# A change to a kernel

A Trainium2 kernel in Tile. Each change is traced through the code before it is run; then its result is given, and at the end why.

## The inputs

From the reference program:

~~~python
kernel_name = 'mk_xattn_ffn_d4_seqx_r4_9437e5'
~~~

The reference program's inputs, by name, type and shape:

~~~text
x: float32 [16, 256, 256]
ctx_1024: float32 [16, 256, 256]
mask_BxS2_ik0: int32 [16, 256]
L0_xattn_Wq: float32 [256, 256]
L0_xattn_Wk: float32 [256, 256]
L0_xattn_Wv: float32 [256, 256]
L0_ffn_Wg: float32 [8, 256]
L0_ffn_ln_scale: float32 [8, 256]
L0_ffn_ln_bias: float32 [8, 256]
L0_ffn_W1: float32 [8, 256, 64]
L0_ffn_b1: float32 [8, 64]
L0_ffn_W2: float32 [8, 64, 256]
L0_ffn_b2: float32 [8, 256]
L1_xattn_w_q: float32 [256, 256]
L1_xattn_w_kv: float32 [256, 512]
L1_xattn_w_proj: float32 [256, 256]
L1_xattn_b_proj: float32 [256]
L1_xattn_g_x: float32 [256]
L1_xattn_b_x: float32 [256]
L1_xattn_g_kv: float32 [256]
L1_xattn_b_kv: float32 [256]
L1_ffn_Wg: float32 [256, 16]
L1_ffn_W1: float32 [16, 256, 1024]
L1_ffn_A1: float32 [16, 256, 16]
L1_ffn_B1: float32 [16, 16, 1024]
L1_ffn_W2: float32 [16, 1024, 256]
L1_ffn_A2: float32 [16, 1024, 16]
L1_ffn_B2: float32 [16, 16, 256]
L2_xattn_Wq: float32 [256, 256]
L2_xattn_bq: float32 [256]
L2_xattn_Wk: float32 [256, 256]
L2_xattn_bk: float32 [256]
L2_xattn_Wv: float32 [256, 256]
L2_xattn_bv: float32 [256]
L2_xattn_Wo: float32 [256, 256]
L2_xattn_bo: float32 [256]
L2_ffn_ln1_w: float32 [256]
L2_ffn_c_attn_w: float32 [256, 768]
L2_ffn_c_proj_w: float32 [256, 256]
L2_ffn_ln2_w: float32 [256]
L2_ffn_router_w: float32 [256, 8]
L2_ffn_w1: float32 [256, 4096]
L2_ffn_w2: float32 [4096, 256]
L3_xattn_g1: float32 [256]
L3_xattn_b1: float32 [256]
L3_xattn_g2: float32 [256]
L3_xattn_b2: float32 [256]
L3_xattn_Wq: float32 [256, 512]
L3_xattn_Wkv: float32 [256, 1024]
L3_xattn_Wout: float32 [512, 256]
L3_xattn_bout: float32 [256]
L3_ffn_weight: float32 [256, 256]
L3_ffn_bias: float32 [256]
~~~

## The kernel

This version passes the check below. Parts that the changes do not touch are left out, as marked.

~~~python
from contextlib import ExitStack, contextmanager
import ml_dtypes
import numpy as np
import concourse.bass as bass
import concourse.tile as tile
from concourse import bass_isa, mybir
F32 = mybir.dt.float32
BF16 = mybir.dt.bfloat16
BF = ml_dtypes.bfloat16
I32 = mybir.dt.int32
U32 = mybir.dt.uint32
AF = mybir.ActivationFunctionType
# ... lines 13 to 16 left out
P = 128
B = 16
S = 256
D = 256
NI = S // P
NC = D // P
# ... lines 23 to 36 left out
class Stack:
# ... lines 38 to 48 left out
    def side(self, n=10**6, keep=0):
        for _ in range(min(n, len(self.sides) - keep)):
            self.sides.pop(0)()
    def side_sums(self):
        if self.ps_side is not None:
            return self.tile(self.ps_side, [P, 2, S], "side")
        pool, tag = self.ps_spare
        return self.tile(pool, [P, 2, NI, S], tag)[:, 0]
    def name(self, what):
        self.uid += 1
        return f"{what}_{self.uid}"
    @contextmanager
    def psum(self, big, out, one):
        with ExitStack() as ctx:
            pool = lambda name, bufs: ctx.enter_context(
                self.tc.tile_pool(name=self.name(name), bufs=bufs, space=bass.MemoryType.PSUM)
# ... lines 65 to 67 left out
    def tile(self, pool, shape, tag, dtype=F32):
        return pool.tile(shape, dtype, tag=tag, name=self.name(tag))
# ... lines 70 to 98 left out
    def loaded(self, key, shape, dtype=F32):
        t = self.tile(self.keep, shape, key, dtype)
        self.nc.scalar.dma_start(t, self.a[key])
        return t
    def load_rows(self, first, behind):
        nc = self.nc
        for b in range(first, behind):
            t = self.tile(self.keep, [P, NI, D], f"x{b}")
            nc.sync.dma_start(t, self.a["x"][b].rearrange("(i p) d -> p i d", p=P))
            self.x.append(t)
    def context(self, pool, b):
        t = self.tile(pool, [P, NI, D], "ctx")
        self.nc.sync.dma_start(t, self.a["ctx_1024"][b].rearrange("(i p) d -> p i d", p=P))
        return t
    def column(self, pool, key, n):
        t = self.tile(pool, [P, n], key)
        self.nc.sync.dma_start(t, self.a[key])
        return t
    def row(self, pool, key, n=D):
        t = self.tile(pool, [1, n], key)
        self.nc.sync.dma_start(t, self.a[key])
        return t
    def row_all(self, pool, key, n=D):
        t = self.tile(pool, [P, n], key)
        self.nc.sync.dma_start(t, self.a[key].partition_broadcast(P))
        return t
    def matrix(self, pool, src, tag, n):
        t = self.tile(pool, [P, src.shape[0] // P, n], tag)
        self.nc.sync.dma_start(t, src.rearrange("(c p) n -> p c n", p=P))
        return t
    def mean_var(self, pool, src, tag):
# ... lines 130 to 132 left out
        for i in range(NI):
            nc.vector.bn_stats(st[:, i, :], src[:, i, :])
# ... lines 135 to 147 left out
    def centred(self, pool, src, mv, r, tag):
        t = self.tile(pool, [P, NI, D], tag)
        self.centre(t, src, mv, r)
        return t
    def centre(self, into, src, mv, r):
        for i in range(NI):
            self.nc.vector.tensor_scalar(
                into[:, i, :], src[:, i, :], mv[:, i, 0:1], r[:, i : i + 1], ALU.subtract, ALU.mult
            )
    def transposed(self, src, dst, scale=None, shift=None, ps=None):
# ... lines 158 to 160 left out
        for c in range(NC):
            for i in range(NI):
                nc.tensor.transpose(
                    ps[:, c, i * P : (i + 1) * P], src[:, i, c * P : (c + 1) * P], self.ident
# ... lines 165 to 215 left out
    def attention16(self, plan, *, after=None, **how):
# ... lines 217 to 219 left out
        with ExitStack() as ctx:
            pool = lambda name, bufs: ctx.enter_context(
                tc.tile_pool(name=self.name(name), bufs=bufs, reuse_waits="tile")
            )
            self.att1, self.att, self.att3 = pool("a1", 1), pool("a2", 2), pool("a3", 3)
# ... lines 225 to 229 left out
            with tc.manual_schedule(engines=ALL):
# ... lines 231 to 239 left out
                at = lambda b: work[b] if 0 <= b < B else None
                lags = [lag for step in plan for _, lag in step]
                for it in range(-max(lags), B - min(lags)):
                    if self.ready and self.ready.asked <= it + 4 < B:
                        self.fetches += self.ready.fetched(it + 4)
                    for s in range(8):
                        self.scores(at(it), at(it + 1), s)
# ... lines 247 to 251 left out
                        for piece, lag in plan[s]:
                            if piece == "chores":
                                for _ in range(min(3, len(self.chores)) if it >= 0 else 0):
                                    self.chores.pop(0)()
                            elif at(it + lag):
                                getattr(self, "do_" + piece.rstrip("0123"))(at(it + lag), *map(int, piece[len(piece.rstrip("0123")):]))
                        if at(it + 1) or at(it - 2):
                            for jobs in [self.fetches or self.puts] + ([self.puts] if s in (1, 3) else []):
                                if jobs:
                                    if at(it + 1):
                                        self.in_step(at(it + 1), s)
# ... lines 263 to 289 left out
    def do_results(self, w):
        if self.ready:
            if "results" not in w:
                w["results"] = self.ready.combine(w["b"])
            for _ in range(3):
# ... lines 295 to 313 left out
    def do_q(self, w, t=None):
# ... lines 315 to 320 left out
        ps = self.half(w, "psq", how["wq"], w["xT"], t)
# ... lines 322 to 334 left out
    def do_k(self, w, t):
        nc, how = self.nc, self.how
        ps = self.half(w, "psk", how["wk"], w["cT"], t)
# ... lines 338 to 344 left out
    def half(self, w, key, m, src, t):
        if t == 0:
            w[key] = self.tile(self.ps_1, [P, 2, S], "ps1")
        for c in range(NC):
            self.nc.tensor.matmul(
                w[key][:, t, :], m[:, c, t * P : (t + 1) * P], src[:, c, :], start=c == 0, stop=c == NC - 1
            )
        return w[key]
    def half_of_rows(self, w, key, src, m, i):
        if i == 0:
            w[key] = self.tile(self.ps_1, [P, NI, D], "ps1")
        for c in range(NC):
            self.nc.tensor.matmul(
                w[key][:, i, :], src[:, c, i * P : (i + 1) * P], m[:, c, :], start=c == 0, stop=c == NC - 1
            )
        return w[key]
    def do_v(self, w, i):
        nc, how = self.nc, self.how
        ps = self.half_of_rows(w, "psv", w["cT"], how["wv"], i)
# ... lines 364 to 367 left out
        into, part = v[:, :, :, 0:16], heads(ps)
        if how.get("relu"):
            nc.scalar.activation(into, part, AF.Relu)
        else:
            nc.scalar.copy(into, part)
    def scores(self, we, wm, s):
        nc, causal, masked, scale = self.nc, self.is_causal, self.masked, self.how["scale"]
        t, e, jj = s // 4, s // 2 % 2, s % 2
        rows = lambda j: slice(32 * j, 32 * j + (32 if e else 16))
        group = lambda j: slice(32 * j, 32 * j + 32)
# ... lines 378 to 381 left out
        for i in range(NI):
            at = slice(i * P, (i + 1) * P)
            for u in range(2):
                if we:
# ... lines 386 to 388 left out
                    nc.tensor.matmul(
                        pe[:, u, i, lo:S], k[rows(j), t, at], q[rows(j), t, lo:S], start=True, stop=False
                    )
                if wm:
# ... lines 393 to 395 left out
                    nc.tensor.matmul(
                        pm[:, u, i, 0:hi], q[rows(j), t, at], k[rows(j), t, 0:hi], start=True,
                        stop=not (causal or masked),
                    )
                if we:
                    j = 2 * jj + u
                    sel = self.sel[:, e, :] if not masked else we["fill"][:, e, at]
# ... lines 403 to 411 left out
            if wm and causal:
                for g in range(4):
                    for u in range(2):
                        rows_of = group(2 * (1 - jj) + u)
                        nc.tensor.matmul(
                            pm[:, u, i, at], self.parts[rows_of, g], self.causal[rows_of, g], start=False, stop=g == 3
# ... lines 418 to 433 left out
        if wm:
            into = wm["max"][:, t, :, 2 * (1 - jj) : 2 * (1 - jj) + 2, e, 0].rearrange("p i u -> p u i")
            if causal:
                for i in range(NI):
                    nc.vector.tensor_reduce(
                        into[:, :, i], pm[:, :, i, 0 : (i + 1) * P], AX.X, ALU.max, negate=True
                    )
            else:
                nc.vector.tensor_reduce(into, pm, AX.X, ALU.max, negate=True)
# ... lines 443 to 453 left out
        ps = self.tile(self.ps_1, [P, S], "ps1", BF16)
# ... lines 455 to 477 left out
    def do_quotients(self, w, t):
        nc = self.nc
        if t == 0:
            w["o"] = self.tile(self.att1, [P, NI, D], "o")
        ps = self.tile(self.ps_1, [P, NI, 2, P], "ps1")
# ... lines 483 to 485 left out
        ps = ps.rearrange("p i e (j r) -> p i (e j) r", r=32)
# ... lines 487 to 505 left out
        ps = self.half_of_rows(w, "pso", w["oT"], self.how["wo"], i)
# ... lines 507 to 509 left out
    def weights16(self, name, out=True):
        keys = ("wq", "wk", "wv") + (("wo",) if out else ())
        return {k: self.matrix(self.aw, self.a[name + k], k, D) for k in keys}
# ... lines 513 to 522 left out
    def attention64(self, *, after, **how):
        nc, tc = self.nc, self.tc
        self.how, self.after = how, after
        plan = [[(p[:-2], int(p[-2:])) for p in step.split()] for step in self.PLAN64]
        with ExitStack() as ctx:
            pool = lambda name, bufs, **kw: ctx.enter_context(
                tc.tile_pool(name=self.name(name), bufs=bufs, reuse_waits="tile", **kw)
            )
            space = dict(space=bass.MemoryType.PSUM)
            self.att1, self.att, self.pTs = pool("a1", 1), pool("a2", 2), pool("a4", 4)
            self.ps_m, self.ps_t, self.ps_1 = pool("ps_m", 2, **space), pool("ps_t", 1, **space), pool("ps_1", 3, **space)
            with tc.manual_schedule(engines=ALL):
                work = [{"b": b, "P": {}, "PT": {}, "oT": None} for b in range(B)]
                at = lambda b: work[b] if 0 <= b < B else None
                self.ps_spare, self.v_free = (self.ps_m, "psm"), (2,)
                self.ready.standing(self.att1)
                for it in range(-3, B + 3):
                    if self.ready.asked <= it + 3 < B:
                        self.fetches += self.ready.fetched(it + 3)
                    for s in range(8):
                        self.side(2 if it < 0 else 10**6)
                        for piece, lag in plan[s]:
                            name = piece.rstrip("0123")
                            if piece == "chores":
                                for _ in range(min(3, len(self.chores))):
# ... lines 548 to 551 left out
                            elif at(it + lag):
                                getattr(self, name + "64")(at(it + lag), *map(int, piece[len(name) :]))
# ... lines 554 to 569 left out
    def results64(self, w):
        if "results" not in w:
            w["results"] = self.ready.combine(w["b"])
        for _ in range(2):
# ... lines 574 to 584 left out
    def half64(self, m, src, t):
        ps = self.tile(self.ps_1, [P, 2, S], "ps1")
        for u in range(2):
            for c in range(NC):
                self.nc.tensor.matmul(
                    ps[:, u, :], m[:, c, (2 * t + u) * P : (2 * t + u + 1) * P], src[:, c, :],
# ... lines 591 to 598 left out
    def scores64(self, w, t):
        q, k = w["q"], w["k"]
        pm = w["pm", t] = self.tile(self.ps_m, [P, 2, NI, S], "psm")
        for i in range(NI):
            for u in range(2):
                rows = slice(HD * u, HD * u + HD)
# ... lines 605 to 610 left out
        p, pm = self.tile(self.pTs, [P, 2, NI, S], "P"), w.pop(("pm", t))
# ... lines 612 to 628 left out
        ps = self.tile(self.ps_t, [P, NI, S], "pst")
# ... lines 630 to 646 left out
    def p64(self, w, i):
        nc, xs, wo = self.nc, self.x[w["b"]][:, i, :], self.how["wo"]
        ps = self.tile(self.ps_1, [P, D], "ps1")
# ... lines 650 to 652 left out
    def weights64(self, pool):
        return {k: self.tile(pool, [P, 4 if k == "wo" else NC, D if k == "wo" else HN * HD], k) for k in ("wq", "wk", "wv", "wo")}
# ... lines 655 to 658 left out
    def layer0(self):
        nc, tc, a = self.nc, self.tc, self.a
        with ExitStack() as ctx:
            own = ctx.enter_context(tc.tile_pool(name="l0", bufs=1))
            w = self.weights16("L0_", out=False)
            r = Routed(self, own, e=8, k=1, run=8, hidden=64, gate="L0_wg", tag="L0")
            t = {}
            def weights(one):
                t["w1"] = self.tile(one, [P, NC, 8, 64], "w1")
                for c in range(NC):
                    nc.sync.dma_start(t["w1"][:, c], a["L0_w1"][:, c * P : (c + 1) * P, :].rearrange("e p h -> p e h"))
                for key in ("ls", "lb"):
                    t[key] = self.tile(one, [P, NC, 8], key)
                    nc.sync.dma_start(t[key], a["L0_" + key].rearrange("(c p) e -> p c e", p=P))
                t["b1"] = self.tile(one, [64, 8], "b1")
                nc.sync.dma_start(t["b1"], a["L0_b1"])
                nc.sync.dma_start(r.w2[0:64], a["L0_w2"].rearrange("e h d -> h e d"))
                nc.sync.dma_start(r.w2[64:65], a["L0_b2"])
            def scaled(one):
                both = self.tile(one, [P, 8, NC * 64 + 1], "w1b")
                nc.vector.memset(both, 0.0)
                for c in range(NC):
                    nc.vector.tensor_tensor(
                        both[:, :, c * 64 : (c + 1) * 64], t["w1"][:, c], bcast(t["ls"][:, c], 2, 64), ALU.mult
                    )
                ps = self.tile(self.ps_1, [64, 8], "ps1")
                for e in range(8):
                    for c in range(NC):
                        nc.tensor.matmul(
                            ps[:, e : e + 1], t["w1"][:, c, e, :], t["lb"][:, c, e : e + 1],
                            start=c == 0, stop=c == NC - 1,
                        )
                nc.vector.tensor_tensor(both[0:64, :, NC * 64], ps, t["b1"], ALU.add)
                nc.sync.dma_start(r.w1.rearrange("(e p) n -> p e n", p=P), both)
            def after(b, rows):
                mv = self.mean_var(self.att, rows, "i")
                rs = self.rstd(self.att, mv, "i", True)
                yield
                xn = self.centred(self.att, rows, mv, rs, "rn")
                yield
                yield from r.route(self.att, b, xn)
            self.begin1()
            with tc.tile_pool(name="l0w", bufs=1) as one:
                load = lambda first: lambda: self.load_rows(first, min(first + 4, B))
                clear, *zeros = r.clear(one)
                self.chores += [load(4), r.constants, clear, r.begin, lambda: weights(one), load(8)]
                self.chores += [load(12), self.load1, *zeros]
                for n, fill in enumerate(self.ahead1.fills()):
                    self.chores.insert(8 + 2 * n, fill)
                self.chores.insert(10, lambda: scaled(one))
                self.attention16("L0", relu=True, scale=0.25, after=after, later=self.ahead1, rows=lambda: self.load_rows(1, 4), **w)
            self.next_weights = {k: self.matrix(self.aw, a["L1_" + k], k, D) for k in ("wq", "wo")}
            with self.low_rank1():
                r.experts(AF.Gelu, head=(14, 10), each=1, keep=10, sides=True)
    def begin1(self):
        self.held1 = ExitStack()
        self.right = lambda name, bufs, held=self.held1: held.enter_context(
            self.tc.tile_pool(name=name, bufs=bufs, side="right")
        )
        one, a = self.right("l1a", 1), self.a
        w = {k: self.tile(one, [P, NC, D], k) for k in ("wk", "wv")}
        scale, shift = self.tile(one, [P, 2], "gkv"), self.tile(one, [P, 2], "bkv")
        def load1():
            for k in ("wk", "wv"):
                self.nc.sync.dma_start(w[k], a["L1_" + k].rearrange("(c p) n -> p c n", p=P))
            self.nc.sync.dma_start(scale, a["L1_gkv"])
            self.nc.sync.dma_start(shift, a["L1_bkv"])
        self.load1 = load1
        self.ahead1 = Ahead(self, self.right, "L1", **w, norm=True, scale=scale, shift=shift, masked=True)
    @contextmanager
    def low_rank1(self):
        nc, a = self.nc, self.a
        own = self.right("l1", 1)
        r = self.routed1 = Routed(self, own, e=16, k=4, run=4, hidden=1024, gate="L1_wg", tag="L1")
        with ExitStack() as held:
            lora = self.right("lora", 3, held)
            def load(e):
                def go():
                    nc.sync.dma_start(r.w2[:, e], a["L1_w2"][e].rearrange("(f p) d -> p f d", p=P))
                return go
            def low_rank(e, half):
# ... lines 740 to 770 stand in the diff
            pieces.insert(6, r.begin)
            sums = [low_rank(e, half) for e in range(4) for half in range(2)]
            self.sides += [sums[0][0], sums[1][0]]
            for n, (_, first, second) in enumerate(sums):
                if n % 2 == 0:
                    self.sides.append(load(n // 2))
                self.sides += [*pieces[:2], *(read for read, *_ in sums[n + 2 : n + 3]), first, second]
                del pieces[:2]
            self.sides += pieces
            yield
    def layer1(self):
        r, w = self.routed1, self.next_weights
        with self.held1:
            self.held2 = ExitStack()
            pool = lambda name, bufs: self.held2.enter_context(self.tc.tile_pool(name=name, bufs=bufs))
            one = pool("l2x", 1)
            kv = {k: self.matrix(self.aw, self.a["L2_" + k], k, D) for k in ("wk", "wv")}
            self.ahead2 = Ahead(
                self, pool, "L2", **kv, k_add=self.column(one, "L2_bk", 2), v_add=self.row_all(one, "L2_bv")
            )
            with self.tc.tile_pool(name="l1x", bufs=1) as own:
                col = lambda key: self.column(own, key, 2)
                def after(b, rows):
                    mv = self.mean_var(self.att, rows, "i")
                    rs = self.rstd(self.att, mv, "i")
                    yield
                    xn = self.centred(self.att, rows, mv, rs, "rn")
                    yield
                    yield from r.route(self.att, b, xn)
                self.attention16(
                    "L1", scale=0.25, q_twice=True, q_scale=col("L1_gx"), q_shift=col("L1_bx"), masked=True,
                    o_add=self.row_all(own, "L1_bo"), after=after, ahead=self.ahead1, later=self.ahead2, **w,
                )
            w = self.next_weights = {k: self.matrix(self.aw, self.a["L2_" + k], k, D) for k in ("wq", "wo")}
            r.experts(AF.Gelu_apprx_tanh, head=(8, 4), sides=True)
    def layer2_attention(self):
        w = self.next_weights
        with self.held2, self.tc.tile_pool(name="l2a", bufs=1) as own:
            self.attention16(
                "L2", scale=0.25, q_add=self.column(own, "L2_bq", 2), o_add=self.row_all(own, "L2_bo"),
                ahead=self.ahead2, banks=(3, 1, 1), **w,
            )
    def layer2_ffn(self, loads, w3):
        nc, tc, a = self.nc, self.tc, self.a
        with ExitStack() as ctx:
            own = ctx.enter_context(tc.tile_pool(name="l2", bufs=1))
            w = self.weights16("L2f_")
            ln1 = self.column(own, "L2f_ln1", 2)
            r = Routed(
                self, own, e=8, k=2, run=8, hidden=512, gate="L2f_wg", tag="L2", scale=self.column(own, "L2f_ln2", 2),
                w1=a["L2f_w1"],
            )
            def load(e):
                def go():
                    at = slice(e * 512, e * 512 + 512)
                    nc.sync.dma_start(r.w2[:, e], a["L2f_w2"][at, :].rearrange("(f p) d -> p f d", p=P))
                return go
            self.chores += [r.constants, *(load(e) for e in range(3)), r.begin, *(load(e) for e in range(3, 8)), *loads]
            def after(b, rows):
                mv = self.mean_var(self.att, rows, "i")
                rs = self.rstd(self.att, mv, "i")
                yield
                xn = self.centred(self.att, rows, mv, rs, "rn")
                nc.gpsimd.tensor_tensor(self.x[b], self.x[b], rows, ALU.add)
                yield
                yield from r.route(self.att, b, xn)
            self.held3 = ExitStack()
            pool = lambda name, bufs: self.held3.enter_context(self.tc.tile_pool(name=name, bufs=bufs, side="right"))
            one = pool("l3x", 1)
            col = lambda key: self.column(one, key, 2)
            self.ahead3 = Ahead(
                self, pool, "L3", wk=w3["wk"], wv=w3["wv"], norm=True, scale=col("L3_g2"), shift=col("L3_b2"),
            )
            self.attention16(
                "L2f", own=True, causal=True, scale=0.25, q_twice=True, q_scale=ln1, inner=True, after=after,
                later=self.ahead3, **w
            )
            r.experts(AF.Gelu, head=(12, 7), each=1, keep=24, sides=True)
    def layer3_attention(self, w):
        nc, a = self.nc, self.a
        with self.held3, self.tc.tile_pool(name="l3", bufs=1) as own:
            col = lambda key: self.column(own, key, 2)
# ... lines 853 to 869 left out
    def fp8_scale(self, pool, sums, amax, tag):
        nc = self.nc
        row = self.tile(sums, [P, 2, S], "ps1")[0:1, 0, 0:P]
# ... lines 873 to 880 left out
    def fp8_rounded(self, pool, src, s, s20, dst, n):
        nc = self.nc
        t, big = self.tile(pool, [P, NC, n], "t8"), self.tile(pool, [P, NC, n], "big8")
        nc.scalar.activation(big, src, AF.Copy, scale=s20)
        nc.scalar.activation(t, src, AF.Copy, scale=s)
# ... lines 886 to 890 left out
    def layer3(self, out, w):
        nc, tc = self.nc, self.tc
        with ExitStack() as ctx:
# ... lines 894 to 896 left out
            wt, bias = self.tile(one, [P, NC, D], "w"), self.tile(one, [3, D], "bias")
# ... lines 898 to 900 left out
            wq = self.tile(one, [P, NC, D], "wq8", BF16)
            def scaled(sums, values, tag):
                n = values.shape[-1]
                ps = self.tile(sums, [P, 2, S], "ps1")[:, 0, 0:n]
# ... lines 905 to 911 left out
            def rounded():
# ... lines 913 to 919 left out
                self.fp8_rounded(one, wt, both[:, 0:1], both[:, 1:2], wq, D)
# ... lines 921 to 925 left out
            sums, ps_1 = (ctx.enter_context(tc.tile_pool(name=n, bufs=b, **space)) for n, b in (("pss", 2), ("psq", 4)))
            with tc.manual_schedule(engines=ALL):
                x_max = self.tile(one, [P, 1], "x_max")
                nc.vector.tensor_reduce(x_max, self.x_maxes, AX.X, ALU.max)
                s, inv = self.fp8_scale(one, sums, x_max, "x")
# ... lines 931 to 935 left out
                three = scaled(sums, three, "x")
                nc.vector.tensor_scalar(bias, bias, three[0:3, 0:1], ws[0:3, 0:1], ALU.mult, ALU.mult)
                bias3 = self.tile(one, [3, D], "bias3", BF16)
                for n in range(3):
                    part = self.tile(one, [3, D], f"part{n}", BF16)
# ... lines 941 to 943 left out
                    at = self.ident[0:3, n : n + 1]
                    if n == 0:
                        nc.vector.tensor_scalar(bias3, part, at, None, ALU.mult)
                    else:
                        nc.vector.scalar_tensor_tensor(bias3, part, at, bias3, ALU.mult, ALU.add)
# ... lines 949 to 953 left out
                for b in range(B):
                    ps = self.tile(ps_1, [P, NI, D], "psq")
# ... lines 956 to 963 left out
                    o = self.tile(two, [P, NI, D], "o16", BF16)
# ... lines 965 to 967 left out
    def run(self, out):
        self.load_rows(0, 1)
        self.constants()
        self.sent = self.tile(self.dram, [8 * Routed.region, D], "sent")
        self.results = self.tile(self.dram, [Routed.most * P, D], "results")
# ... lines 973 to 975 left out
        with self.tc.tile_pool(name="l3w", bufs=1) as pool:
# ... lines 977 to 979 left out
class Ahead:
    def __init__(self, stack, pool, name, *, wk, wv, norm=False, scale=None, shift=None, k_add=None, v_add=None, masked=False):
        s = self.s = stack
        self.one, self.two, self.four = (pool(what, n) for what, n in (("ahead1", 1), ("ahead2", 2), ("ahead4", 4 if norm else 3)))
# ... lines 984 to 1046 left out
    def turn(self, w):
        w["cT"] = self.s.tile(self.two, [P, NC, S], "cT")
        self.s.transposed(w["ctx"], w["cT"], self.scale, self.shift, self.s.side_sums())
    def keys(self, w, h):
# ... lines 1051 to 1054 left out
        ps = s.side_sums()
# ... lines 1056 to 1070 left out
    def values(self, w):
        s, nc = self.s, self.s.nc
        ps = s.side_sums()
# ... lines 1074 to 1080 left out
        into, part = v[:, :, :, 0:16], heads(ps)
        if self.v_add is not None:
            nc.vector.tensor_tensor(into, part, heads(bcast(self.v_add, 1, NI)), ALU.add)
        else:
            nc.scalar.copy(into, part)
        (nc.scalar if self.v_add is None else nc.sync).dma_start(self.v[w["b"]], v)
    def values64(self, w, i):
        s, nc = self.s, self.s.nc
        v = w["v"] = w.get("v", s.vs[s.v_free[w["b"] % len(s.v_free)]].rearrange("p i h d -> p i (h d)"))
        ps = s.side_sums().rearrange("p u n -> p (u n)")
# ... lines 1091 to 1095 left out
class Routed:
    rows = B * S
    region = rows + P
    most = 132
    def __init__(self, stack, pool, *, e, k, run, hidden, gate, tag, scale=None, w1=None):
# ... lines 1101 to 1106 left out
        self.tiles = self.rows * k * run // e // P + (run - 1 if self.by_choice else 0)
# ... lines 1108 to 1115 left out
        if self.small:
            self.w2 = tile([hidden + 1, run, D], "rw2")
        else:
            self.w2 = tile([P, run, self.nf, D], "rw2")
        self.wg = tile([P, NC, e], "rwg")
        self.c, self.todo = {}, [(self.wg, s.a[gate].rearrange("(c p) e -> p c e", p=P))]
        def load(key, shape, dtype=F32, part=None):
            t = self.c[key] = tile(shape, key, dtype)
            src = s.a[f"{key}_{tag}"] if f"{key}_{tag}" in s.a else s.a[key]
            self.todo.append((t, src if part is None else src[:, 0:part]))
# ... lines 1126 to 1142 left out
    def constants(self):
        for t, src in self.todo:
            self.nc.sync.dma_start(t, src)
    def begin(self):
        self.nc.vector.tensor_copy(self.next, self.c["c_base"])
    def clear(self, pool):
        z = self.s.tile(pool, [P, 4, D], "zeros")
        into = self.s.results.rearrange("(p r) d -> p r d", p=P)
# ... lines 1151 to 1154 left out
        def some(r):
            return lambda: [self.nc.sync.dma_start(into[:, r + n : r + n + 4, :], z) for n in (0, 4) if r + n < self.most]
        return [first, *(some(r) for r in range(0, self.most, 8))]
    def route(self, pool, b, xn):
# ... lines 1159 to 1188 left out
        here = slice(NI * b, NI * (b + 1))
# ... lines 1190 to 1195 left out
        ps = s.tile(s.ps_1, [P, 3, run], "ps1")
# ... lines 1197 to 1216 left out
        def put(i, j):
            def go():
# ... lines 1219 to 1223 left out
                if self.scatters:
                    s.tc.declare_no_dep(go, group=self.group, reason="each row has a place of its own")
# ... lines 1226 to 1246 left out
    def ends(self, pool):
# ... lines 1248 to 1250 left out
        rows, whole = tile([P, run], "rows"), tile([P, run], "whole", I32)
# ... lines 1252 to 1256 left out
        sums, end = tile([P, run, run], "sums"), tile([P, run], "end")
        tt(sums, bcast(n, 1, run), c["c_upto"], ALU.mult)
        nc.vector.tensor_reduce(end, sums, AX.X, ALU.add)
# ... lines 1260 to 1269 left out
        expert, before, most = tile("expert"), tile("before"), tile("most")
# ... lines 1271 to 1285 left out
    def indices(self, pool, rows, n, end):
# ... lines 1287 to 1289 left out
        shift, edge, more = tile([P, run], "shift"), tile([P, run], "edge"), tile([P, run], "more")
# ... lines 1291 to 1302 left out
        if self.by_choice:
            def of(x, tag):
# ... lines 1305 to 1309 left out
            shift = of(shift, "of_shift")
            yield
            edge = of(edge, "of_edge")
            yield
            more = of(more, "of_more")
# ... lines 1315 to 1319 left out
        at = tile(list(pos.shape), "at")
        tt(at, pos, edge, ALU.is_ge)
        tt(at, at, more, ALU.mult)
        yield
        tt(at, at, shift, ALU.add)
        tt(at, at, pos, ALU.add)
        nc.vector.tensor_copy(index, at)
        yield
    def experts(self, func, head=(0, 0), each=0, keep=0, sides=False):
        s, nc, tc, a = self.s, self.nc, self.s.tc, self.s.a
        run, hidden = self.run, self.hidden
        w2 = self.w2.rearrange("p e d -> p (e d)") if self.small else self.w2.rearrange("p e f d -> p (e f d)")
        unit = hidden if self.small else NC * hidden
        eng = mybir.EngineType
        why = "worked out from counts of rows, which bound it"
# ... lines 1335 to 1338 left out
        with ExitStack() as ctx:
# ... lines 1340 to 1352 left out
            both = s.tile(one, [P, 3], "both")
# ... lines 1354 to 1369 left out
            def registers(t):
                if t % 8 == 0:
                    at = slice(t, min(t + 8, P))
                    _, r = nc.values_load_multi_w_load_instructions(
                        regs[:, 0, at], engines=[eng.SP], min_val=0, max_val=far,
                        skip_runtime_bounds_check_because=why,
                    )
                    _, p = nc.values_load_multi_w_load_instructions(
                        regs[:, 1, at], engines=[eng.PE], min_val=0, max_val=most,
                        skip_runtime_bounds_check_because=why,
                    )
                    _, w = nc.values_load_multi_w_load_instructions(
                        regs[:, 2, at], engines=[eng.SP], min_val=0, max_val=w1_most,
# ... lines 1383 to 1386 left out
            def load(start):
                x = s.tile(eight, [P, D], "ex")
                go = nc.sync.dma_start(x, self.sent[bass.ds(start, P), :]).ins
                for put in self.scatters:
                    tc.add_manual_dep(go, put.name, DATA, reason="rows of any scatter")
                return x
            def load_w1(at):
                ws = []
                for g in range(self.groups):
                    ws.append(s.tile(w1s, [P, self.w1.shape[-1]], "ew1"))
                    nc.sync.dma_start(ws[-1], self.w1[bass.ds(at + g * P, P), :])
# ... lines 1398 to 1408 left out
            def hiddens(t, ws, xT):
# ... lines 1410 to 1419 left out
                for g, w in enumerate(ws):
                    ph = s.tile(ps, [P, 4, P], "psh")
                    for f in range(4):
                        for c in range(NC):
                            at = c * self.wide + f * P
                            nc.tensor.matmul(
                                ph[:, f, :], w[:, at : at + P], xT[:, c, :], start=c == 0, stop=c == NC - 1
# ... lines 1427 to 1429 left out
            def result(into, place, hT):
                py = s.tile(ps1, [P, D], "psy")
                if self.small:
                    nc.tensor.matmul(py, hT, w2[:, bass.ds(place * 4, D)], start=True, stop=True)
                else:
                    for f in range(self.nf):
                        nc.tensor.matmul(
                            py, hT[:, f, :], w2[:, bass.ds(place + f * D, D)], start=f == 0, stop=f == self.nf - 1
                        )
                y = s.tile(four, [P, D], "ey")
                nc.scalar.copy(y, py)
                nc.scalar.dma_start(self.results[into, :], y)
# ... lines 1442 to 1453 left out
            for t in range(many):
# ... lines 1455 to 1471 left out
                result(slice(t * P, (t + 1) * P), places[t], hT.pop(t))
# ... lines 1473 to 1478 left out
            with tc.If(more > many):
# ... lines 1480 to 1487 left out
                nc.vector.tensor_scalar(late[:, 1, :], expert, float(unit), None, ALU.mult)
                nc.vector.tensor_scalar(late[:, 2, :], expert, float(w1_unit), None, ALU.mult)
                with tc.For_i(0, left, 1) as t:
                    start = nc.values_load(late[:, 0, bass.ds(t, 1)], engines=[eng.SP], max_val=far, **limits)
                    place = nc.values_load(late[:, 1, bass.ds(t, 1)], engines=[eng.PE], max_val=most, **limits)
                    at = nc.values_load(late[:, 2, bass.ds(t, 1)], engines=[eng.SP], max_val=w1_most, **limits)
                    result(bass.ds((t + many) * P, P), place, hiddens(0, load_w1(at), turned(load(start))))
            s.ready = self
    def standing(self, pool):
        self.turns = []
        for u in range(2):
            y = self.s.tile(pool, [P, NI, self.slots, D], f"fetched{u}")
            if not self.by_choice:
                self.nc.vector.memset(y, 0.0)
            self.turns.append(y)
        for b in range(self.asked):
            for go in self.fetched(b):
                go()
    def fetched(self, b):
        def fetch(i, j):
            return lambda: self.nc.gpsimd.indirect_dma_start(
                out=self.turns[b % 2][:, i, j, :], out_offset=None, in_=self.results,
                in_offset=bass.IndirectOffsetOnAxis(ap=self.index[:, NI * b + i, j : j + 1], axis=0),
                bounds_check=self.all_tiles * P - 1, oob_is_err=False,
            )
        return [fetch(i, j) for i in range(NI) for j in range(self.slots)]
    def combine(self, b):
        nc, y, xs = self.nc, self.turns[b % 2], self.s.x[b]
        if self.k == 1:
            yield nc.vector.tensor_tensor(xs, y[:, :, 0, :], xs, ALU.add)
            return
        for i in range(NI):
            for j in range(self.slots):
                yield nc.vector.scalar_tensor_tensor(
                    xs[:, i, :], y[:, i, j, :], self.gates[:, NI * b + i, j : j + 1], xs[:, i, :],
                    ALU.mult, ALU.add,
                )
def split(w):
    w = w.reshape(*w.shape[:-1], 2, 2, 4, 16)
    return np.swapaxes(w, -3, -2).reshape(*w.shape[:-4], 256)
def columns(v):
    return np.ascontiguousarray(v.reshape(-1, P).T)
def laid_out(i):
    i = {k: np.asarray(v) for k, v in i.items()}
    a = {k: i[k] for k in ("x", "ctx_1024", "mask_BxS2_ik0")}
    place = np.arange(P) % 32
    a["c_ident"] = np.eye(P, dtype=np.float32)
    a["c_ident_b"] = a["c_ident"].astype(BF)
    a["c_odd"] = (place >= 16).astype(np.float32)[:, None]
    a["c_sel_col"] = np.stack([(place // 3 == e).astype(np.float32) for e in range(2)], 1)
    a["c_sel_max"] = np.repeat(a["c_sel_col"][:, :, None], P, 2).astype(BF)
    is_fill = (place >= FILL_ROW) & (place < FILL_ROW + 3)
    a["c_fill_ones"] = np.repeat(is_fill[:, None], P, 1).astype(BF)
    fill, col = 4.0 * MASK_FILL, np.zeros(P, np.float32)
    for n in range(3):
        part = float(np.float32(fill).astype(BF))
        col[place == FILL_ROW + n] = part
        fill -= part
    a["c_fill_col"] = col[:, None]
    above = np.arange(P)[None, :] > np.arange(P)[:, None]
    parts = lambda m: np.tile(m.reshape(4, 32, P).swapaxes(0, 1), (4, 1, 1)).astype(BF)
    a["c_parts"], a["c_causal"] = parts(np.eye(P)), parts(np.where(above, CAUSAL_FILL, 0.0))
    every = lambda x: np.broadcast_to(np.asarray(x, np.float32), (P, *np.shape(x)))
    for tag, (e, k, run) in {"L0": (8, 1, 8), "L1": (16, 4, 4), "L2": (8, 2, 8)}.items():
        a[f"c_below_{tag}"] = every(np.tril(np.ones((run, run)), -1))
        a[f"c_upto_{tag}"] = every(np.tril(np.ones((run, run))))
    a["c_before"] = np.triu(np.ones((P, P)), 1).astype(BF)
    a["c_ones_b"] = np.ones((P, P), BF)
    a["c_jk"] = every(np.arange(2))
    a["c_base"] = every(np.arange(8) * Routed.region)
    a["c_p"] = np.arange(P, dtype=np.float32)[:, None]
    a["c_tile_no"] = np.arange(Routed.most, dtype=np.float32)[None]
    a["L0_wq"], a["L0_wk"] = split(i["L0_xattn_Wq"].T), split(i["L0_xattn_Wk"].T)
    a["L0_wv"] = i["L0_xattn_Wv"].T
    a["L0_wg"], a["L0_ls"], a["L0_lb"] = i["L0_ffn_Wg"].T, i["L0_ffn_ln_scale"].T, i["L0_ffn_ln_bias"].T
    a["L0_w1"], a["L0_b1"] = i["L0_ffn_W1"], i["L0_ffn_b1"].T
    a["L0_w2"], a["L0_b2"] = i["L0_ffn_W2"], i["L0_ffn_b2"][None]
    a["L1_wq"], a["L1_wk"] = split(i["L1_xattn_w_q"]), split(i["L1_xattn_w_kv"][:, :D])
    a["L1_wv"], a["L1_wo"] = i["L1_xattn_w_kv"][:, D:], i["L1_xattn_w_proj"]
    a["L1_bo"] = i["L1_xattn_b_proj"]
# ... lines 1568 to 1575 stand in the diff
    a["L2_bv"], a["L2_bo"] = i["L2_xattn_bv"], i["L2_xattn_bo"]
    qkv = i["L2_ffn_c_attn_w"]
    a["L2f_wq"], a["L2f_wk"], a["L2f_wv"] = split(qkv[:, :D]), split(qkv[:, D : 2 * D]), qkv[:, 2 * D :]
    a["L2f_wo"] = i["L2_ffn_c_proj_w"]
    a["L2f_ln1"], a["L2f_ln2"] = columns(i["L2_ffn_ln1_w"]), columns(i["L2_ffn_ln2_w"])
    a["L2f_wg"], a["L2f_w2"] = i["L2_ffn_router_w"], i["L2_ffn_w2"]
    a["L2f_w1"] = i["L2_ffn_w1"].reshape(NC, P, 8, 512).transpose(2, 1, 0, 3).reshape(8 * P, NC * 512)
    a["L3_wq"], a["L3_wk"] = i["L3_xattn_Wq"], i["L3_xattn_Wkv"][:, :512]
    a["L3_wv"], a["L3_wo"] = i["L3_xattn_Wkv"][:, 512:], i["L3_xattn_Wout"]
    for k in ("g1", "b1", "g2", "b2"):
        a["L3_" + k] = columns(i["L3_xattn_" + k])
    a["L3_bo"] = i["L3_xattn_bout"][None]
    a["L3_w"], a["L3_bias"] = i["L3_ffn_weight"].T, i["L3_ffn_bias"][None]
    return {k: np.ascontiguousarray(v) for k, v in a.items()}
def kernel(**inputs):
    import concourse.bacc as bacc
    from concourse.bass_utils import run_bass_kernel_spmd
    nc = bacc.Bacc("TRN2", target_bir_lowering=False, num_devices=1)
    arrays = {f"in_{k}": v for k, v in laid_out(inputs).items()}
    aps = {
        k[3:]: nc.dram_tensor(k, v.shape, mybir.dt.from_np(v.dtype), kind="ExternalInput").ap()
        for k, v in arrays.items()
    }
    out = nc.dram_tensor("out", (B, S, D), F32, kind="ExternalOutput").ap()
    with tile.TileContext(nc) as tc, ExitStack() as ctx:
        Stack(ctx, tc, aps).run(out)
    r = run_bass_kernel_spmd(nc, [arrays], core_ids=[0])
    return r.results[0]["out"]
~~~

## The check

Each version is built for the chip and then run in the instruction-level simulator with its race detector on. The run must end, and the outputs must be finite and agree with the reference within bounds. A version can fail by a data race, a semaphore race, a deadlock, NaN or inf, wrong values, a read of memory that it has not written, or a refusal by the build. The simulator fills memory that was never written with NaN and refuses most reads of bytes that still belong to an earlier tile. Tile gives a tile its slot at its first write; tiles of one tag take their slots in the order in which the code first writes them, while other ready work may be reordered; a deadlock over slots is found when the kernel is built.

## Change 1, to the kernel above

~~~diff
--- before.py
+++ after.py
@@ -740,31 +740,33 @@
                 at = slice(half * 512, half * 512 + 512)
                 t = {}
                 def read():
-                    for key, n, src in (
-                        ("a1", D, a["L1_a1t"][e]), ("b1", 512, a["L1_b1"][e, :, at]),
-                        ("a2", 512, a["L1_a2t"][e, :, at]), ("b2", D, a["L1_b2"][e]),
-                    ):
-                        t[key] = self.tile(lora, [16, n], key)
-                        nc.sync.dma_start(t[key], src)
+                    low = t["low"] = self.tile(lora, [2 * 32, 1152], "low")
+                    nc.sync.dma_start(low, a["L1_low"][2 * e + half])
                     t["w1"] = self.tile(lora, [P, NC, 512], "w1")
                     nc.sync.dma_start(t["w1"], a["L1_w1"][e, :, at].rearrange("(c p) f -> p c f", p=P))
                 def first():
+                    ps = [self.side_sums() for _ in range(NC)]
                     for c in range(NC):
-                        ps = self.side_sums().rearrange("p u n -> p (u n)")
-                        nc.tensor.matmul(ps, t["a1"][:, c * P : (c + 1) * P], t["b1"], start=True, stop=True)
+                        of = t["low"][32 * c : 32 * c + 16]
+                        nc.tensor.matmul(
+                            ps[c].rearrange("p u n -> p (u n)"), of[:, 0:P], of[:, P : P + 512], start=True, stop=True
+                        )
+                    for c in range(NC):
                         into = t["w1"][:, c, :]
-                        nc.vector.tensor_tensor(into, ps, into, ALU.add)
+                        nc.vector.tensor_tensor(into, ps[c].rearrange("p u n -> p (u n)"), into, ALU.add)
                     row = (2 * e + half) * P
                     nc.sync.dma_start(r.w1[row : row + P, :], t["w1"].rearrange("p c f -> p (c f)"))
                 def second():
-                    for f in range(0, 4, 2):
-                        ps = self.side_sums()
+                    ps = [self.side_sums() for _ in range(2)]
+                    for f in range(2):
                         for u in range(2):
+                            of = t["low"][32 * u : 32 * u + 16]
                             nc.tensor.matmul(
-                                ps[:, u, :], t["a2"][:, (f + u) * P : (f + u + 1) * P], t["b2"], start=True, stop=True
+                                ps[u][:, f, :], of[:, 640 + f * P : 640 + f * P + P], of[:, 896:1152], start=True, stop=True
                             )
-                        into = r.w2[:, e, 4 * half + f : 4 * half + f + 2, :]
-                        nc.vector.tensor_tensor(into, ps, into, ALU.add)
+                    for u in range(2):
+                        into = r.w2[:, e, 4 * half + 2 * u : 4 * half + 2 * u + 2, :]
+                        nc.vector.tensor_tensor(into, ps[u], into, ALU.add)
                 return read, first, second
             r.constants()
             pieces, self.sides = self.sides, []
@@ -1568,8 +1570,15 @@
     for k in ("g_x", "b_x", "g_kv", "b_kv"):
         a["L1_" + k.replace("_", "")] = columns(i["L1_xattn_" + k])
     a["L1_wg"], a["L1_w1"], a["L1_w2"] = i["L1_ffn_Wg"], i["L1_ffn_W1"][:4], i["L1_ffn_W2"][:4]
-    a["L1_a1t"], a["L1_b1"] = i["L1_ffn_A1"][:4].transpose(0, 2, 1), i["L1_ffn_B1"][:4]
-    a["L1_a2t"], a["L1_b2"] = i["L1_ffn_A2"][:4].transpose(0, 2, 1), i["L1_ffn_B2"][:4]
+    low = np.zeros((4, 2, 2, 32, 1152), np.float32)
+    for h in range(2):
+        for n in range(2):
+            at = slice(512 * h + 256 * n, 512 * h + 256 * n + 256)
+            low[:, h, n, 0:16, 0:128] = i["L1_ffn_A1"][:4, P * n : P * n + P, :].transpose(0, 2, 1)
+            low[:, h, n, 0:16, 128:640] = i["L1_ffn_B1"][:4, :, 512 * h : 512 * h + 512]
+            low[:, h, n, 0:16, 640:896] = i["L1_ffn_A2"][:4, at, :].transpose(0, 2, 1)
+            low[:, h, n, 0:16, 896:] = i["L1_ffn_B2"][:4]
+    a["L1_low"] = low.reshape(8, 64, 1152)
     a["L2_wq"], a["L2_wk"] = split(i["L2_xattn_Wq"]), split(i["L2_xattn_Wk"])
     a["L2_wv"], a["L2_wo"] = i["L2_xattn_Wv"], i["L2_xattn_Wo"]
     a["L2_bq"], a["L2_bk"] = columns(split(i["L2_xattn_bq"])), columns(split(i["L2_xattn_bk"]))
~~~

### Trace

1. The diff, hunk by hunk.
- `read()`: the four tiles `a1`, `b1`, `a2`, `b2` become one tile `low`, shape [64, 1152] fp32, pool `lora` (bufs 3), filled by one DMA from `a["L1_low"][2 * e + half]`. `w1` is untouched.
- `first()`: both PSUM tiles from `side_sums()` are taken first. Two matmuls read partitions 0:16 and 32:48 of `low`, and the two adds follow.
- `second()`: two PSUM tiles `ps[0]` and `ps[1]`, matmuls in the order f outer, u inner, into `ps[u][:, f, :]`. The adds go into `r.w2[:, e, 4 * half + 2 * u : ... + 2, :]`.
- `laid_out`: builds `low` as (4, 2, 2, 32, 1152) and reshapes it to (8, 64, 1152). The keys `L1_a1t`, `L1_b1`, `L1_a2t`, `L1_b2` go away.

2. Host layout. Does index `2 * e + half` select the right block? The reshape merges (e, h) into 2e+h and (n, row) into 32n+row, so block n starts at partition 32n.
- Columns: 0:128, 128:640, 640:896, 896:1152; the widths 128+512+256+256 sum to 1152.
- A1[:4, 128n:128n+128, :] transposed is (4,16,128). The old `a1` tile was [16, D], so A1 is (·,256,16), and the shapes fit.
- B1 slice is (4,16,512); the A2 slice of 256 rows transposed is (4,16,256); B2 is (4,16,256).
- Rows 16:32 and 48:64 are zeros from `np.zeros`. The DMA writes the whole tile and the matmuls read only 0:16 and 32:48, so no unwritten byte is read.
- In the printed code the removed keys were read only in the removed `read()` lines.

3. Values in `first()`. Old: `a1[:, c*128:(c+1)*128]` against `b1[e, :, half*512:+512]`.
- c=0: partitions 0:16, columns 0:128 hold A1ᵀ[:, 0:128]; columns 128:640 hold B1 for this half.
- c=1: partitions 32:48 hold A1ᵀ[:, 128:256] and the same B1.
- The output is [128, 512] fp32, 2048 bytes per partition, one bank. `into = t["w1"][:, c, :]` is paired with `ps[c]`. The products equal the old ones.

4. Values in `second()`. Old: chunk g = f+u in 0..3 of the half used A2ᵀ columns half*512 + 128g and landed in `w2` chunk 4*half+g.
- New: block u, columns 640+128f, hold A2ᵀ column 512*half + 256u + 128f, which is chunk 2u+f.
- It is written to `ps[u][:, f, :]` and added into `w2` chunk 4*half+2u+f.
- e=0, half=0, f=0, u=0: hidden rows 0:128, chunk 0. f=0, u=1: rows 256:384, chunk 2. f=1, u=0: rows 128:256, chunk 1.
- Last, e=3, half=1, f=1, u=1: block index 7, rows 896:1024, chunk 7, inside the 8 chunks of hidden 1024.
- All four agree with the old mapping.

5. Operand legality. Is a start at partition 32 allowed? The Trainium skill, "TensorE: Matmul & The Clock Gate", states that the row position comes from the partition where both operands start in SBUF, at 0, 32, 64 or 96. Both operands are slices of one `of`, so they start together at 0 or 32. K=16, M=128, N=512 or 256. Line `k[rows(j), t, at], q[rows(j), t, lo:S]` has the same form: 16 rows from 32j. Each vector add has one PSUM input and one SBUF input, as before. The operands are legal.

6. Row tiles and banks. Do two row tiles write one bank at once? The Trainium skill, "PSUM — Partial Sum Buffer", warns that different row tiles must not access one bank together.
- `first()`: row 0 writes `ps[0]`, row 32 writes `ps[1]`; these are separate live tiles and so separate banks.
- `second()`: `of` and `ps` are both indexed by u, so `ps[0]` is only written from row 0 and `ps[1]` only from row 32.
- Across calls, a slot written from row 32 may next be written from row 0 or by a full-height matmul. That is a new tile, whose first write waits for the release behind the vector add of the earlier tile.
- `ps[u][:, f, :]` closes the question.

7. Written-bits. Every matmul has `start=True, stop=True`. f=1 clears the bits of the bank that holds the f=0 result, but data stays and nothing accumulates. Both halves, 2×256 columns, are written before the add reads `ps[u]`. In the spare path `side_sums()` returns `[:, 0]` of a [P, 2, NI, S] tile of 4096 bytes, the first bank; (u n) merges contiguously as it did before.

8. Slots. Two `side_sums()` tiles are now live together; before, each was written and then read before the next. Can a one-slot tag deadlock?
- With bufs 1, `ps[1]` needs the slot of `ps[0]`, released after the add c=0.
- In `first()` that add depends only on matmul c=0, which is ahead on the tensor queue: matmul 0, add 0, matmul 1, add 1 is a valid order even with one slot.
- In `second()` the order is `ps[0]` f0, `ps[1]` f0, `ps[0]` f1. With one slot and that order kept, the first write of `ps[1]` waits for the add of `ps[0]`, which needs the matmul behind it: a cycle. With two slots there is none.
- Where do these jobs run? `low_rank1` adds them to `self.sides` around `r.experts(AF.Gelu, head=(14, 10), each=1, keep=10, sides=True)`. The pool `ps_side` is set in lines that are left out, so its bufs is not known; `keep=10` may also leave the last jobs to the layer 1 attention, whose `ps_spare` is left out too.
- The one printed spare is `(self.ps_m, "psm")` with bufs 2. Expert sums printed are `psh` and `psy`, one bank each.
- The question stays open on an unseen count; no printed line sets it to 1.

9. `lora` slots and space. Reads run two ahead: `sums[0][0]`, `sums[1][0]`, then read n+2 before first n and second n. Three `low` tiles are live against bufs 3. Read n+3 comes after second n, the last reader of `low` n, in code order. Old bytes per partition per slot: 1024+2048+2048+1024 = 6144; new: 4608. Over three slots 4608 bytes are freed.

10. Ordering. The four removed DMAs carried only Tile's waits, now replaced by one wait on `low`. The adds into `r.w2` still follow `load(n // 2)` through the tile's write-then-read dependency. The store to `r.w1` follows both adds into `w1`.

11. Weighing. Values, shapes, legality, space and written-bits close on printed lines. The riskiest new access is the pair of row-tiled writes into PSUM, closed by `ps[u][:, f, :]` with `of = t["low"][32 * u : 32 * u + 16]`. The remaining possible fault is a slot deadlock in `second()` should the side tag have one slot, which the printed lines do not show. The forecast is a pass, with deadlock as the main alternative.

Verdict before the run: it passes the check (chance of passing: 66 in 100).

### Result

The version passed the check. It also gave the right result on a Trainium2 chip.

## Why change 1 passed

A near version failed with a data race:

~~~text
PsumBankConflict: PSUM bank conflict (core 0): PE WRITE(side_1438_6045) and the earlier PE WRITE(side_1438_6045) both use PSUM bank 4, partitions 0-31, and nothing orders them: the earlier instruction is PE instruction #3509 and engine PE is only synchronized with PE instructions through #3508. PSUM collision: two Tensor Engine matmuls from different row tiles (stationary operands at SBUF partitions 0 and 32, tiling mode 32x128) write the same PSUM bank quadrant (partitions 0-127 and 0-127) without ordering. The PE array runs different row tiles of one tiling mode concurrently; on trn2 this is NRT error 1004 (PSUM_COLLISION) at 4 or more fp32 columns per matmul and silently wrong sums at 1-2 [cut]
~~~

From that version to this one (the hunks that bear on the fault; one other is left out):

~~~diff
--- before.py
+++ after.py
@@ -741,15 +741,15 @@
                 t = {}
                 def read():
-                    low = t["low"] = self.tile(lora, [P, 2, P + D], "low")
+                    low = t["low"] = self.tile(lora, [2 * 32, 1152], "low")
                     nc.sync.dma_start(low, a["L1_low"][2 * e + half])
                     t["w1"] = self.tile(lora, [P, NC, 512], "w1")
                     nc.sync.dma_start(t["w1"], a["L1_w1"][e, :, at].rearrange("(c p) f -> p c f", p=P))
-                def products(low, sums):
-                    for n in (0, 2, 1, 3):
-                        rows = slice(32 * n, 32 * n + 16)
-                        nc.tensor.matmul(sums[n], low[rows, 0:P], low[rows, P : P + D], start=True, stop=True)
                 def first():
                     ps = [self.side_sums() for _ in range(NC)]
-                    products(t["low"][:, 0, :], [ps[n // 2][:, n % 2, :] for n in range(4)])
+                    for c in range(NC):
+                        of = t["low"][32 * c : 32 * c + 16]
+                        nc.tensor.matmul(
+                            ps[c].rearrange("p u n -> p (u n)"), of[:, 0:P], of[:, P : P + 512], start=True, stop=True
+                        )
                     for c in range(NC):
                         into = t["w1"][:, c, :]
@@ -759,5 +759,10 @@
                 def second():
                     ps = [self.side_sums() for _ in range(2)]
-                    products(t["low"][:, 1, :], [ps[n // 2][:, n % 2, :] for n in range(4)])
+                    for f in range(2):
+                        for u in range(2):
+                            of = t["low"][32 * u : 32 * u + 16]
+                            nc.tensor.matmul(
+                                ps[u][:, f, :], of[:, 640 + f * P : 640 + f * P + P], of[:, 896:1152], start=True, stop=True
+                            )
                     for u in range(2):
                         into = r.w2[:, e, 4 * half + 2 * u : 4 * half + 2 * u + 2, :]
~~~

The change stacks the low-rank factors at partitions 0 and 32 of `low`, so neighbouring matmuls run on different row tiles. The deciding rule is in the message and in the Trainium skill, "PSUM — Partial Sum Buffer": different row tiles of one tiling mode must not write one bank quadrant together, and queue order on the tensor engine does not separate them.

One index picks both the row tile and the PSUM tile: `of = t["low"][32 * u : 32 * u + 16]` with `ps[u][:, f, :]`, and `32 * c` with `ps[c]`. A [P, 2, S] fp32 tile is 2048 bytes per partition, one bank, written from one row tile only. The old code read every operand from partition 0, so two matmuls into one tile shared a row tile.

The near version paired `rows = slice(32 * n, 32 * n + 16)` with `ps[n // 2][:, n % 2, :]`. `ps[0]` was written from partition 0 (n=0) and 32 (n=1), `ps[1]` from 64 and 96. The message names partitions 0 and 32, one tile `side_1438_6045` and bank 4, so the pair is n=0 and n=1, likely in `first()`. The order (0, 2, 1, 3) put one matmul between them but no wait. The message gives error 1004 on trn2 at 4 or more fp32 columns per matmul, and these matmuls write 256; no chip run of that version is shown.

The trace in hindsight. The forecast was right. Step 6 decided it: `of` and `ps` share one index, so each bank has a single row tile, the exact pairing the near version broke. Two details are false as worded, and neither changes its step's conclusion. Step 5 gave `rows(j)` as 16 rows from 32j, which holds only for e = 0; for e = 1 it is 32 rows. Step 8 said the add c=0 in `first()` depends only on matmul c=0, but it also waits for the DMA into `t["w1"]`, which needs no PSUM slot. Step 8 rested on left-out lines, the bufs of the tag behind `side_sums()`. The build found no slot deadlock, which settles that doubt for this version; the count itself stays unprinted. Step 2 took the shapes of A1, B1, A2 and B2 from the old tiles, and step 10 covered only printed uses of the removed loads; the correct outputs in the simulator and on the chip bear both out.

To carry over. When a change moves small-K matmul operands to SBUF partitions 0, 32, 64 or 96, list for each PSUM bank the start partitions of the matmuls that write it; on trn2 two row tiles of one tiling mode that would write one bank quadrant need separate banks or quadrants, or operands moved to one row tile, or a wait for the earlier matmul or an explicit drain between them, since issue order alone does not separate them.
